# A change to a kernel

A Trainium2 kernel in raw Bass. Each change is traced through the code before it is run; then its result is given, and at the end why.

## The inputs

From the reference program:

~~~python
kernel_name = 'mk_seq_preln_d1_jaxref_r8_72a439'
_drawn_inputs = setup_inputs
def setup_inputs(seed: int=0):
    np.random.seed(seed)
    _w = jnp.asarray
    def _L0_attn_setup():
        import jax, jax.numpy as jnp
        import numpy as np
        B, N, D = (4, 512, 128)
        H, F = (16, 128)
        HD = D // H
        key = jax.random.key(seed)
        k1, k2, k3, k4, k5 = jax.random.split(key, 5)
        x = jax.random.normal(k1, (B, N, D), dtype=jnp.float32)
        W_qkv = jax.random.normal(k2, (3 * D, D), dtype=jnp.float32) * np.sqrt(2.0 / D)
        proj = jax.random.normal(k3, (H, HD, F), dtype=jnp.float32) / np.sqrt(HD)
        W_out = jax.random.normal(k4, (D, D), dtype=jnp.float32) * np.sqrt(2.0 / D)
        b_out = jnp.zeros((D,), dtype=jnp.float32)
        return {'x': x, 'W_qkv': W_qkv, 'proj': proj, 'W_out': W_out, 'b_out': b_out}
    _L0_attn_in = _L0_attn_setup()
    def _L0_ffn_setup():
        import jax, jax.numpy as jnp
        import numpy as np
        EMBED_DIM = 128
        HIDDEN_DIM = 512
        NUM_EXPERTS = 8
        TOP_K = 2
        key = jax.random.key(seed)
        ks = jax.random.split(key, 4)
        std1 = float(np.sqrt(2.0 / EMBED_DIM))
        std2 = float(np.sqrt(2.0 / HIDDEN_DIM))
        x = jax.random.normal(ks[0], (1, 256, EMBED_DIM), dtype=jnp.float32)
        w_router = jax.random.normal(ks[1], (EMBED_DIM, NUM_EXPERTS), dtype=jnp.float32) * 0.02
        w1 = jax.random.normal(ks[2], (NUM_EXPERTS, EMBED_DIM, HIDDEN_DIM), dtype=jnp.float32) * std1
        b1 = jnp.zeros((NUM_EXPERTS, HIDDEN_DIM), dtype=jnp.float32)
        w2 = jax.random.normal(ks[3], (NUM_EXPERTS, HIDDEN_DIM, EMBED_DIM), dtype=jnp.float32) * std2
        b2 = jnp.zeros((NUM_EXPERTS, EMBED_DIM), dtype=jnp.float32)
        return {'x': x, 'w_router': w_router, 'w1': w1, 'b1': b1, 'w2': w2, 'b2': b2}
    _L0_ffn_in = _L0_ffn_setup()
    _d = {'L0_attn_x': _L0_attn_in['x'], 'L0_attn_W_qkv': _L0_attn_in['W_qkv'], 'L0_attn_proj': _L0_attn_in['proj'], 'L0_attn_W_out': _L0_attn_in['W_out'], 'L0_attn_b_out': _L0_attn_in['b_out'], 'L0_ffn_w_router': _L0_ffn_in['w_router'], 'L0_ffn_w1': _L0_ffn_in['w1'], 'L0_ffn_b1': _L0_ffn_in['b1'], 'L0_ffn_w2': _L0_ffn_in['w2'], 'L0_ffn_b2': _L0_ffn_in['b2']}
    _x0 = _d['L0_attn_x']
    _d['L0_attn_x'] = jax.random.normal(jax.random.fold_in(jax.random.key(seed), 1), (8, 256, 128), dtype=_x0.dtype)
    del _x0
    return _d
def setup_inputs(seed=0):
    import zlib
    import numpy as np
    out = dict(_drawn_inputs(seed))
    spreads = {'L0_attn_b_out': (0.0, 0.1), 'L0_ffn_b1': (0.0, 0.377), 'L0_ffn_b2': (0.0, 0.378)}
    factors = {}
    for name, (base, spread) in spreads.items():
        noise = np.random.default_rng([zlib.crc32(name.encode()), seed]).standard_normal(out[name].shape)
        drawn = base * np.exp(spread * noise) if base else spread * noise
        out[name] = jnp.asarray(drawn.astype(out[name].dtype))
    for name, factor in factors.items():
        out[name] = (out[name] * factor).astype(out[name].dtype)
    return out
~~~

## The kernel

This version passes the check below. Parts that the changes do not touch are left out, as marked.

~~~python
import math
from contextlib import ExitStack
import concourse.bass as bass
from concourse import mybir
F32 = mybir.dt.float32
F32R = mybir.dt.float32r
BF16 = mybir.dt.bfloat16
U32 = mybir.dt.uint32
I32 = mybir.dt.int32
ALU = mybir.AluOpType
ACT = mybir.ActivationFunctionType
AX = mybir.AxisListType
P = 128
D = 128
B, N = 8, 256
T = B * N // P
TPB = N // P
H, HD, F = 16, 8, 128
G = 4
HG = H // G
KS = 97
U = 16
RING = 4
FR = 8
SLOT = 16
CH = 4
TC = T // CH
E, HID = 8, 512
C = HID // P
EPS = 1e-5
WARM_UP = 3
CONSTS = 5
RT = 4
NR = T // RT
ROW = 130
BT = 256
CAP = T * P + BT
NB = 23
TRASH = E * CAP
XG_ROWS = TRASH + BT
FAR = 1 << 20
XS = 6
WS = 4
YS = 4
GS = 3
GT = 512
TG = GT // P
NG = T // TG
CV = dict(expert=(0, E), base=(E, 2 * E), thr=(2 * E, 3 * E), one=(3 * E, 4 * E),
          blk=(4 * E, 4 * E + NB), blkrow=(4 * E + NB, 4 * E + 2 * NB))
CV_COLS = 4 * E + 2 * NB
def build(nc, x, wqkvT, proj3, woT, bout, wr, wcat, b1, b2, ident, upper, cvec, dest, xg, out):
    with ExitStack() as ctx:
        def sb(name, shape, dt=F32):
            return ctx.enter_context(nc.sbuf_tensor(name, shape, dt))
        def ps(name, shape):
            return ctx.enter_context(nc.psum_tensor(name, shape, F32))
        def sem(name):
            return ctx.enter_context(nc.semaphore(name))
        ident_s = sb("ident_s", [P, P])
        wqkvT_s = sb("wqkvT_s", [D, 3 * D])
        woT_s = sb("woT_s", [D, D])
        bout_s = sb("bout_s", [P, D])
        proj_st = sb("proj_st", [KS, H * F], F32R)
        wr_s = sb("wr_s", [D, E])
        w_raw = sb("w_raw", [P, 2, 2, HID])
        w1 = sb("w1", [P, E, 2, HID], F32R)
        w2 = sb("w2", [P, E, C, 2, D], F32R)
        b1_s = sb("b1_s", [P, E, C])
        b2_s = sb("b2_s", [E, D])
        upper_s = sb("upper_s", [P, P])
        upper_b = sb("upper_b", [P, P], BF16)
        ones_b = sb("ones_b", [P, P], BF16)
        cv = sb("cv", [P, CV_COLS])
        dest_s = sb("dest_s", [P, T], U32)
        fill = sb("fill", [P, 2, ROW])
        half_neg = sb("half_neg", [P, TC])
        warm = sb("warm", [P, 1])
        x_all = sb("x_all", [P, T, D])
        stats = sb("stats", [P, T, 6])
        mv = sb("mv", [P, T, 2])
        rstd = sb("rstd", [P, T])
        qk_hi = sb("qk_hi", [D, 2, T * P], F32R)
        qk_lo = sb("qk_lo", [D, 2, T * P], F32R)
        v_all = sb("v_all", [P, T, D])
        v_z = sb("v_z", [P, 2, TPB, H, 2 * SLOT])
        stack = sb("stack", [P, 2, G, 2, N], F32R)
        exps = sb("exps", [P, RING, 512])
        feats = sb("feats", [P, FR, 512])
        kvT = sb("kvT", [P, 2 * F])
        kv_z = sb("kv_z", [F, H, 2 * SLOT])
        atT = sb("atT", [P, 2 * N])
        rden = sb("rden", [P, TPB * H])
        attn = sb("attn", [P, TPB, D])
        attnT = sb("attnT", [D, N])
        stats2 = sb("stats2", [P, TPB, 6])
        mv2 = sb("mv2", [P, TPB, 2])
        rstd2 = sb("rstd2", [P, TPB])
        xn2 = sb("xn2", [P, 2, 2, RT, ROW])
        xn2T = sb("xn2T", [D, 2, N])
        lmax = sb("lmax", [P, T])
        ls = sb("ls", [P, T, E])
        lexp = sb("lexp", [P, T, E])
        lsum = sb("lsum", [P, T])
        top8 = sb("top8", [P, T, 8])
        etop = sb("etop", [P, T, 2])
        topi = sb("topi", [P, T, 8], U32)
        topf = sb("topf", [P, T, 2])
        chosen = sb("chosen", [P, T, 2, E])
        mask = sb("mask", [P, T, E], BF16)
        run = sb("run", [P, NR, E], BF16)
        part = sb("part", [P, E])
        rank_s = sb("rank_s", [P, RT, E])
        prod = sb("prod", [P, RT, 2, E])
        posf = sb("posf", [P, T, 2])
        posu = sb("posu", [P, T, 2], U32)
        nblk = sb("nblk", [P, E])
        upto = sb("upto", [P, E])
        eblk = sb("eblk", [P, NB])
        first = sb("first", [P, NB])
        rowf = sb("rowf", [P, NB])
        rowi = sb("rowi", [P, NB], I32)
        ei = sb("ei", [P, NB], I32)
        b1_blk = sb("b1_blk", [P, WS, C])
        endi = sb("endi", [P, E], I32)
        xn = feats[:, 0:2, :].rearrange("p k (j d) -> p k j d", d=D)
        proj_raw = feats[0:KS - 1, 4:8, :].rearrange("p a n -> p (a n)")
        xnT = exps[:, 0:2, :]
        st_f = stack[:].bitcast(F32)
        w1_f = w1[:].bitcast(F32)
        spare = w_raw[:].rearrange("p a b n -> p (a b n)")
        taken = [0]
        def of_spare(n):
            taken[0] += n
            assert taken[0] <= 4 * HID
            return spare[:, taken[0] - n:taken[0]]
# ... lines 137 to 140 left out
        over = of_spare(E * E).rearrange("p (e j) -> p e j", e=E)
        past = of_spare(NB * E).rearrange("p (k e) -> p k e", e=E)
        pastn = of_spare(NB * E).rearrange("p (k e) -> p k e", e=E)
        st_flat = stack[:].rearrange("p k g s n -> p (k g s n)")
        w1_slot = [st_flat[:, k * 2 * HID:(k + 1) * 2 * HID].rearrange("p (h n) -> p h n", h=2) for k in range(WS)]
# ... lines 146 to 153 left out
        x_lo = [lo_flat[:, 2 * GT * GS + BT * k:2 * GT * GS + BT * (k + 1)] for k in range(WS)]
        y_sum = [exps[:, k, 0:BT].rearrange("p (j d) -> p j d", d=D) for k in range(YS)]
        y_out = [exps[:, k, BT:2 * BT].rearrange("p (j d) -> p j d", d=D) for k in range(YS)]
        gate_T = exps[0:E]
        x_g = x_all[:].rearrange("p (g t) d -> p g (t d)", t=TG)
        x_b = x_all[:].rearrange("p (b j) d -> p b (j d)", j=TPB)
        def cvec_of(name):
            return cv[:, CV[name][0]:CV[name][1]]
# ... lines 162 to 182 left out
        ln_veps = sem("ln_veps")
        ln_rstd = sem("ln_rstd")
        ln_xn = sem("ln_xn")
        xb_done = sem("xb_done")
        xnT_ps = sem("xnT_ps")
        xnT_sb = sem("xnT_sb")
        qk_mm = sem("qk_mm")
        v_mm = sem("v_mm")
        hi_done = sem("hi_done")
        lo_done = sem("lo_done")
        v_done = sem("v_done")
        feat_mm = sem("feat_mm")
        exp_done = sem("exp_done")
        feat_done = sem("feat_done")
        feat_used = sem("feat_used")
        vz_done = sem("vz_done")
        kvT_sb = sem("kvT_sb")
        kvz_ps = sem("kvz_ps")
        kvz_sb = sem("kvz_sb")
        atT_sb = sem("atT_sb")
        atok_ps = sem("atok_ps")
        den_done = sem("den_done")
        rden_done = sem("rden_done")
        attn_done = sem("attn_done")
        attnT_ps = sem("attnT_ps")
        attnT_sb = sem("attnT_sb")
        y_mm = sem("y_mm")
        x1_done = sem("x1_done")
        l2_stats = sem("l2_stats")
        l2_mv = sem("l2_mv")
        l2_veps = sem("l2_veps")
        l2_rstd = sem("l2_rstd")
        l2_xn = sem("l2_xn")
        xn2T_ps = sem("xn2T_ps")
        xn2T_sb = sem("xn2T_sb")
        logit_mm = sem("logit_mm")
        whi_done = sem("whi_done")
        wlo_done = sem("wlo_done")
        ones_done = sem("ones_done")
        route = sem("route")
        shifted = sem("shifted")
        topped = sem("topped")
        lexp_done = sem("lexp_done")
        mask_done = sem("mask_done")
        rank_mm = sem("rank_mm")
        rank_done = sem("rank_done")
        pos_done = sem("pos_done")
        gates_done = sem("gates_done")
        run_done = sem("run_done")
        dest_set = sem("dest_set")
        xn2_twice = sem("xn2_twice")
        sent = [sem("sent_first"), sem("sent_second")]
        count_mm = sem("count_mm")
        list_done = sem("list_done")
        ends_done = sem("ends_done")
        fill_set = sem("fill_set")
        filled = sem("filled")
        base_in = sem("base_in")
        gate_done = sem("gate_done")
        gateT_ps = sem("gateT_ps")
        gateT_sb = sem("gateT_sb")
        bias_mm = sem("bias_mm")
        bias_done = sem("bias_done")
        w1_in = [sem(f"w1_in_{s}") for s in range(WS)]
        xg_in = [sem(f"xg_in_{s}") for s in range(XS)]
        xT_mm = sem("xT_mm")
        xhi_done = sem("xhi_done")
        xlo_done = sem("xlo_done")
        hid_mm = sem("hid_mm")
        gelu_done = sem("gelu_done")
        ghi_act = sem("ghi_act")
        ghi_dve = sem("ghi_dve")
        glo_done = sem("glo_done")
        down_mm = sem("down_mm")
        ysum_done = sem("ysum_done")
        yout_done = sem("yout_done")
        y_sent = [sem(f"y_sent_{s}") for s in range(YS)]
        stack_in = [sem("stack_in_even"), sem("stack_in_odd")]
        stack_first = [sem(f"stack_first_{g}") for g in range(G)]
        def xnT_bank(c):
            return x_ps if c % 2 == 0 else kv_ps
        def tiles_of(r):
            return r * RT, (r + 1) * RT
        block = ctx.enter_context(nc.Block())
        @block.sync
        def _(sp):
            xt = x.rearrange("(t p) d -> p t d", p=P)
            sp.dma_start(x_all[:, 0:TC, :], xt[:, 0:TC, :]).then_inc(x_in[0], 16)
            sp.dma_start(ident_s[:], ident).then_inc(first_in, 16)
            sp.dma_start(wqkvT_s[:], wqkvT).then_inc(first_in, 16)
            sp.dma_start(x_all[:, TC:2 * TC, :], xt[:, TC:2 * TC, :]).then_inc(x_in[1], 16)
            sp.dma_start(x_all[:, 2 * TC:T, :], xt[:, 2 * TC:T, :]).then_inc(x_in[2], 16)
            sp.dma_start(proj_raw, proj3).then_inc(projw_in, 16)
            for k in range(2):
                sp.dma_start(w_raw[:, k, :, :], wcat[k]).then_inc(w_in[k], 16)
            hi_v = qk_hi[:].bitcast(F32).rearrange("p s (b n) -> p s b n", n=N)
            lo_v = qk_lo[:].bitcast(F32).rearrange("p s (b n) -> p s b n", n=N)
            def stack_batch(b):
                k = b % 2
                for g in range(G):
                    there = stack_first[g] if b == 0 else stack_in[k]
                    rows = slice(32 * g, 32 * g + 32)
                    for at, src in ((0, hi_v), (32, lo_v), (64, hi_v)):
                        sp.dma_start(st_f[at:at + 32, k, g, :, :], src[rows, :, b, :]).then_inc(there, 16)
            sp.dma_start(woT_s[:], woT).then_inc(consts_in, 16)
            sp.dma_start(bout_s[:], bout).then_inc(consts_in, 16)
            sp.dma_start(wr_s[:], wr).then_inc(consts_in, 16)
            sp.dma_start(b1_s[:], b1).then_inc(consts_in, 16)
            sp.dma_start(b2_s[:], b2).then_inc(consts_in, 16)
            sp.dma_start(upper_s[:], upper).then_inc(route_in, 16)
            sp.dma_start(cv[:], cvec).then_inc(route_in, 16)
            sp.dma_start(dest_s[:], dest).then_inc(route_in, 16)
            sp.wait_ge(fill_set, 1)
            sp.dma_start(xg[TRASH:TRASH + BT, :].rearrange("(p j) w -> p j w", j=2), fill[:]).then_inc(filled, 16)
            sp.wait_ge(hi_done, 1)
            sp.wait_ge(lo_done, 1)
            stack_batch(0)
            stack_batch(1)
            for b in range(2, B):
                sp.wait_ge(feat_mm, (b - 1) * U)
                sp.wait_ge(hi_done, b // 2 + 1)
                sp.wait_ge(lo_done, b // 2 + 1)
                stack_batch(b)
                sp.wait_ge(wlo_done, 2 * (b - 1))
                sp.dma_start(w_raw[:, b % 2, :, :], wcat[b]).then_inc(w_in[b % 2], 16)
            sp.wait_ge(feat_mm, B * U)
            sp.wait_ge(ends_done, 1)
            sp.wait_ge(wlo_done, 2 * E)
            sp.wait_ge(vz_done, 2 * B)
            def w1_of(k):
                s = k % WS
                if k >= WS:
                    sp.wait_ge(hid_mm, C * (k - WS + 1))
                    sp.wait_ge(gelu_done, C * (k - WS + 1))
                e = sp.value_load(ei[0:1, k:k + 1], min_val=0, max_val=E - 1)
                sp.dma_start(w1_slot_f[s], w1_f[:, bass.ds(e, 1), :, :]).then_inc(w1_in[s], 16)
                sp.dma_start(b1_blk[:, s, :], b1_s[:, bass.ds(e, 1), :]).then_inc(w1_in[s], 16)
            def rows_of(k):
                s = k % XS
                if k >= XS:
                    sp.wait_ge(yout_done, 2 * (k - XS + 1))
                    sp.wait_ge(y_sent[(k - XS) % YS], 32 * ((k - XS) // YS + 1))
                row = sp.value_load(rowi[0:1, k:k + 1], min_val=0, max_val=TRASH)
                sp.dma_start(xgs[:, s, :, :], xg[bass.ds(row, BT), :].rearrange("(j p) w -> p j w", p=P)
                             ).then_inc(xg_in[s], 16)
            for e in range(E):
                row = sp.value_load(endi[0:1, e:e + 1], min_val=0, max_val=TRASH)
                sp.dma_start(xg[bass.ds(row, BT), :].rearrange("(p j) w -> p j w", j=2), fill[:]).then_inc(filled, 16)
            sp.wait_ge(list_done, 2)
            for k in range(2):
                w1_of(k)
            ov = out.rearrange("(t p) d -> p t d", p=P)
            sp.wait_ge(sent[0], 16 * T)
            sp.wait_ge(sent[1], 16 * T)
            sp.wait_ge(filled, 16 * (E + 1))
            for k in range(2):
                rows_of(k)
            sp.wait_ge(bias_done, NG)
            sp.dma_start(ov, x_all[:]).then_inc(base_in, 16)
            for k in range(2, WS):
                w1_of(k)
                rows_of(k)
            for k in range(WS, NB):
                rows_of(k)
                w1_of(k)
            sp.wait_ge(base_in, 16)
            for s in range(YS):
                sp.wait_ge(y_sent[s], 32 * ((NB - s + YS - 1) // YS))
        @block.gpsimd
        def _(pool):
            pool.memset(half_neg[:], -0.5).then_inc(pool_set, 1)
            pool.memset(fill[:], 0.0).then_inc(pool_set, 1)
            pool.wait_ge(pool_set, 2)
            pool.memset(proj_st[96:97, :].bitcast(F32), 1.0).then_inc(ones_set, 1)
            pool.wait_ge(ones_set, 1)
            pool.memset(fill[:].bitcast(U32)[:, :, D], FAR).then_inc(fill_set, 1)
            pool.wait_ge(fill_set, 1)
            for c in range(CH):
                ts = slice(c * TC, (c + 1) * TC)
                pool.wait_ge(ln_mv, TC * (c + 1))
                pool.tensor_scalar(rstd[:, ts], mv[:, ts, 1], EPS, None, ALU.add).then_inc(ln_veps, 1)
                pool.wait_ge(ln_veps, c + 1)
                pool.tensor_tensor(rstd[:, ts], rstd[:, ts], half_neg[:], ALU.pow).then_inc(ln_rstd, 1)
            pool.wait_ge(ln_rstd, CH)
            for k in range(2):
                pool.memset(st_f[96:97, k].rearrange("p g s n -> p (g s n)"), 1.0).then_inc(ones_set, 1)
                pool.wait_ge(ones_set, k + 2)
            pool.memset(v_z[:], 0.0).then_inc(pool_set, 1)
            pool.memset(kv_z[:], 0.0).then_inc(pool_set, 1)
            pool.wait_ge(pool_set, 4)
            ones_at = v_z[:].rearrange("p k j (s l h) c -> p l (k j s) h c", s=2, l=2)
            for l in range(2):
                pool.memset(ones_at[:, l, :, :, SLOT * l + HD], 1.0).then_inc(pool_set, 1)
            v_src = v_all[:].rearrange("p (b j) (s l h d) -> p b l (j s) h d", j=TPB, s=2, l=2, h=HG)
            def v_z_of(b):
                pool.wait_ge(v_done, b // 2 + 1)
                if b >= 2:
                    pool.wait_ge(feat_used, b * U - (2 * U - 8))
                dst = v_z[:, b % 2, :, :, :].rearrange("p j (s l h) c -> p l (j s) h c", s=2, l=2)
                for l in range(2):
                    pool.tensor_copy(dst[:, l, :, :, SLOT * l:SLOT * l + HD], v_src[:, b, l]).then_inc(vz_done, 1)
            def norm_of(b):
                pool.wait_ge(l2_mv, 2 * b + 2)
                pool.tensor_scalar(rstd2[:], mv2[:, :, 1], EPS, None, ALU.add).then_inc(l2_veps, 1)
                pool.wait_ge(l2_veps, b + 1)
                pool.tensor_tensor(rstd2[:], rstd2[:], half_neg[:, 0:TPB], ALU.pow).then_inc(l2_rstd, 1)
                pool.wait_ge(l2_rstd, b + 1)
                k, at = b // 2 % 2, TPB * (b % 2)
                if b >= 4:
                    pool.wait_ge(xn2T_ps, b - 3)
                    pool.wait_ge(xn2_twice, b - 3)
                    for c in range(2):
                        pool.wait_ge(sent[c], 16 * RT * (b // 2 - 1))
                for j in range(TPB):
                    t = b * TPB + j
                    pool.tensor_scalar(xn2[:, k, 0, at + j, 0:D], x_all[:, t, :], mv2[:, j, 0:1], rstd2[:, j:j + 1],
                                       ALU.subtract, ALU.mult).then_inc(l2_xn, 1)
                ts = dest_s[:, b * TPB:(b + 1) * TPB]
                for c in range(2):
                    pool.tensor_copy(xn2_u[:, k, c, at:at + TPB, D], ts).then_inc(dest_set, 1)
            def w_lo_of(e):
                pool.wait_ge(whi_done, 2 * e + 2)
                pool.tensor_tensor(w1[:, e, 1, :], w_raw[:, e % 2, 0, :], w1_f[:, e, 0, :],
                                   ALU.subtract).then_inc(wlo_done, 1)
                pool.tensor_tensor(w2[:, e, :, 1, :], w_raw[:, e % 2, 1, :].rearrange("p (c d) -> p c d", d=D),
                                   w2[:, e, :, 0, :].bitcast(F32), ALU.subtract).then_inc(wlo_done, 1)
            def send(r, c):
                t0, t1 = tiles_of(r)
                pool.wait_ge(gates_done, r + 1)
                pool.wait_ge(pos_done, r + 1)
                pool.wait_ge(dest_set, 4 * (r + 1))
                if c:
                    pool.wait_ge(xn2_twice, 2 * (r + 1))
                else:
                    pool.wait_ge(l2_xn, t1)
                for t in range(t0, t1):
                    pool.indirect_dma_start(out=xg, out_offset=bass.IndirectOffsetOnAxis(posu[:, t, c:c + 1], 0),
                                            in_=xn2[:, r % 2, c, t - t0, :], in_offset=None, bounds_check=XG_ROWS - 1,
                                            oob_is_err=False).then_inc(sent[c], 16)
            v_z_of(0)
            for b in range(B):
                if b + 1 < B:
                    v_z_of(b + 1)
                if b >= 2:
                    norm_of(b - 2)
                if b == 0:
                    pool.wait_ge(consts_in, 16 * CONSTS)
                    pool.wait_ge(ln_xn, T)
                    pool.tensor_tensor(x_all[:], x_all[:],
                                       bout_s[:].rearrange("p (o d) -> p o d", o=1).to_broadcast((P, T, D)),
                                       ALU.add).then_inc(xb_done, 1)
                if b >= 4:
                    send((b - 4) // 2, b % 2)
                w_lo_of(b)
            norm_of(B - 2)
            send(NR - 2, 0)
            norm_of(B - 1)
            send(NR - 2, 1)
            send(NR - 1, 0)
            send(NR - 1, 1)
            pool.wait_ge(base_in, 16)
            for k in range(NB):
                s = k % YS
                if k:
                    pool.wait_ge(y_sent[(k - 1) % YS], 32 * ((k - 1) // YS + 1))
                for j in range(2):
                    pool.wait_ge(yout_done, 2 * k + j + 1)
                    pool.indirect_dma_start(out=out, out_offset=bass.IndirectOffsetOnAxis(
                        xgs_u[:, k % XS, j, D:D + 1], 0), in_=y_out[s][:, j, :], in_offset=None, bounds_check=T * P - 1,
                        oob_is_err=False, compute_op=ALU.add).then_inc(y_sent[s], 16)
        @block.vector
        def _(dve):
            def stats_of(c):
                for t in range(c * TC, (c + 1) * TC):
                    dve.bn_stats(stats[:, t, :], x_all[:, t, :]).then_inc(ln_stats, 1)
                dve.wait_ge(ln_stats, (c + 1) * TC)
                for t in range(c * TC, (c + 1) * TC):
                    dve.bn_aggr(mv[:, t, :], stats[:, t, :]).then_inc(ln_mv, 1)
            def norm_of(c):
                dve.wait_ge(ln_rstd, c + 1)
                if c >= 2:
                    dve.wait_ge(xnT_ps, c - 1)
                for j in range(TC):
                    t = c * TC + j
                    dve.tensor_scalar(xn[:, c % 2, j, :], x_all[:, t, :], mv[:, t, 0:1], rstd[:, t:t + 1],
                                      ALU.subtract, ALU.mult).then_inc(ln_xn, 1)
            def lo_of(c):
                dve.wait_ge(hi_done, c + 1)
                cs = slice(c * TC * P, (c + 1) * TC * P)
                dve.tensor_tensor(qk_lo[:, :, cs], feat_ps[:, 2 * (c % 2):2 * (c % 2) + 2, :],
                                  qk_hi[:, :, cs].bitcast(F32), ALU.subtract).then_inc(lo_done, 1)
            dve.memset(atT[:], 0.0).then_inc(zeros_set, 1)
            dve.memset(ones_b[:], 1.0).then_inc(ones_done, 1)
            dve.wait_ge(x_in[0], 16)
            stats_of(0)
            dve.wait_ge(x_in[1], 16)
            stats_of(1)
            norm_of(0)
            dve.wait_ge(x_in[2], 16)
            stats_of(2)
            norm_of(1)
            stats_of(3)
            norm_of(2)
            lo_of(0)
            norm_of(3)
            lo_of(1)
            dve.wait_ge(proj_split, 1)
            dve.tensor_tensor(proj_st[64:96, :], proj_raw[64:96, :], proj_st[64:96, :].bitcast(F32),
                              ALU.subtract).then_inc(proj_split, 1)
            lo_of(2)
            lo_of(3)
            dve.wait_ge(route_in, 3 * 16)
            dve.tensor_copy(upper_b[:], upper_s[:]).then_inc(ones_done, 1)
            by_head = mix_ps[:].rearrange("p (t c) -> p t c", c=SLOT)
            def l2_stats_of(b):
                dve.wait_ge(x1_done, b + 1)
                for j in range(TPB):
                    dve.bn_stats(stats2[:, j, :], x_all[:, b * TPB + j, :]).then_inc(l2_stats, 1)
            def l2_mv_of(b):
                dve.wait_ge(l2_stats, b * 2 + 2)
                for j in range(TPB):
                    dve.bn_aggr(mv2[:, j, :], stats2[:, j, :]).then_inc(l2_mv, 1)
            def den_of(b):
                dve.wait_ge(atok_ps, b + 1)
                dve.tensor_scalar(rden[:], by_head[:, :, HD], 1e-8, None, ALU.add).then_inc(den_done, 1)
            def rden_of(b):
                dve.wait_ge(den_done, b + 1)
                dve.reciprocal(rden[:], rden[:]).then_inc(rden_done, 1)
            def attn_of(b):
                dve.wait_ge(rden_done, b + 1)
                dve.tensor_tensor(attn[:].rearrange("p j (h d) -> p (j h) d", d=HD), by_head[:, :, 0:HD],
                                  rden[:].rearrange("p (t o) -> p t o", o=1).to_broadcast((P, TPB * H, HD)),
                                  ALU.mult).then_inc(attn_done, 1)
            def x1_of(b):
                dve.wait_ge(y_mm, b + 1)
                dve.tensor_tensor(x_b[:, b, :], mix_ps[:, 0:TPB * D], x_b[:, b, :], ALU.add).then_inc(x1_done, 1)
            steps = 0
            def link(ins):
                nonlocal steps
                steps += 1
                ins.then_inc(route, 1)
            def linked():
                dve.wait_ge(route, steps)
            def over_experts(a, n):
                return a.rearrange("p (t o) -> p t o", o=1).to_broadcast((P, n, E))
            def lmax_of(r):
                t0, t1 = tiles_of(r)
                dve.wait_ge(logit_mm, (r + 1) * RT // TPB)
                link(dve.tensor_reduce(lmax[:, t0:t1], logit_ps[:, t0:t1, :], AX.X, ALU.max))
            def shift_of(r):
                t0, t1 = tiles_of(r)
                linked()
                dve.tensor_tensor(ls[:, t0:t1, :], logit_ps[:, t0:t1, :], over_experts(lmax[:, t0:t1], RT),
                                  ALU.subtract).then_inc(shifted, 1)
            def top_of(r):
                t0, t1 = tiles_of(r)
                dve.wait_ge(shifted, r + 1)
                for t in range(t0, t1):
                    ins = dve.max(top8[:, t, :], ls[:, t, :])
                ins.then_inc(topped, 1)
            def top_index_of(r):
                t0, t1 = tiles_of(r)
                dve.wait_ge(topped, r + 1)
                for t in range(t0, t1):
                    ins = dve.max_index(topi[:, t, :], top8[:, t, :], ls[:, t, :])
                link(ins)
            def topf_of(r):
                t0, t1 = tiles_of(r)
                linked()
                link(dve.tensor_copy(topf[:, t0:t1, :], topi[:, t0:t1, 0:2]))
            def chosen_of(r):
                t0, t1 = tiles_of(r)
                linked()
                en = cvec_of("expert").rearrange("p (o e) -> p o e", o=1).to_broadcast((P, 2 * RT, E))
                tf = topf[:, t0:t1, :].rearrange("p t (c o) -> p (t c) o", o=1).to_broadcast((P, 2 * RT, E))
                link(dve.tensor_tensor(chosen[:, t0:t1].rearrange("p t c e -> p (t c) e"), en, tf, ALU.is_equal))
            def mask_of(r):
                t0, t1 = tiles_of(r)
                linked()
                dve.tensor_tensor(mask[:, t0:t1, :], chosen[:, t0:t1, 0, :], chosen[:, t0:t1, 1, :],
                                  ALU.add).then_inc(mask_done, 1)
            def run_of(r):
                t0, t1 = tiles_of(r)
                dve.wait_ge(mask_done, r + 1)
                by_e = mask[:, t0:t1, :].rearrange("p t e -> p e t")
                link(dve.tensor_reduce(part[:], by_e, AX.X, ALU.add))
                linked()
                if r == 0:
                    dve.tensor_copy(run[:, 0, :], part[:]).then_inc(run_done, 1)
                else:
                    dve.wait_ge(run_done, r)
                    dve.tensor_tensor(run[:, r, :], run[:, r - 1, :], part[:], ALU.add).then_inc(run_done, 1)
            def rank_of(r):
                t0, t1 = tiles_of(r)
                dve.wait_ge(rank_mm, r + 1)
                base = cvec_of("base").rearrange("p (o e) -> p o e", o=1).to_broadcast((P, RT, E))
                dve.tensor_tensor(rank_s[:], rank_ps[:, t0:t1, :], base, ALU.add).then_inc(rank_done, 1)
            def prod_of(r):
                t0, t1 = tiles_of(r)
                dve.wait_ge(rank_done, r + 1)
                rank = rank_s[:].rearrange("p t (o e) -> p t o e", o=1).to_broadcast((P, RT, 2, E))
                link(dve.tensor_tensor(prod[:], chosen[:, t0:t1], rank, ALU.mult))
            def pos_of(r):
                t0, t1 = tiles_of(r)
                linked()
                link(dve.tensor_reduce(posf[:, t0:t1, :], prod[:], AX.X, ALU.add))
            def posu_of(r):
                t0, t1 = tiles_of(r)
                linked()
                dve.tensor_copy(posu[:, t0:t1, :], posf[:, t0:t1, :]).then_inc(pos_done, 1)
            def lsum_of(r):
                t0, t1 = tiles_of(r)
                dve.wait_ge(lexp_done, 2 * r + 2)
                link(dve.tensor_reduce(lsum[:, t0:t1], lexp[:, t0:t1, :], AX.X, ALU.add))
            def rsum_of(r):
                t0, t1 = tiles_of(r)
                linked()
                link(dve.reciprocal(lsum[:, t0:t1], lsum[:, t0:t1]))
            def gates_of(r):
                t0, t1 = tiles_of(r)
                linked()
                if r >= 2:
                    for c in range(2):
                        dve.wait_ge(sent[c], 16 * RT * (r - 1))
                rs = lsum[:, t0:t1].rearrange("p (t o) -> p t o", o=1).to_broadcast((P, RT, 2))
                dve.tensor_tensor(xn2[:, r % 2, :, :, D + 1].rearrange("p c t -> p t c"), etop[:, t0:t1, :], rs, ALU.mult).then_inc(gates_done, 1)
            before = {9: lmax_of, 10: shift_of, 11: top_of, 12: top_index_of, 13: topf_of, 14: chosen_of, 15: mask_of}
# ... lines 610 to 671 left out
            cnt = mix_ps[:, 0:E]
            thr = cvec_of("thr").rearrange("p (o j) -> p o j", o=1).to_broadcast((P, E, E))
            link(dve.tensor_tensor(over, cnt.rearrange("p (e o) -> p e o", o=1).to_broadcast((P, E, E)), thr,
                                   ALU.is_gt))
            dve.tensor_tensor(endi[:], cnt, cvec_of("base"), ALU.add).then_inc(ends_done, 1)
            linked()
            link(dve.tensor_reduce(nblk[:], over, AX.X, ALU.add))
            linked()
            link(dve.tensor_tensor_scan(upto[:], cvec_of("one"), nblk[:], 0.0, ALU.mult, ALU.add))
            linked()
            stop = upto[:].rearrange("p (o e) -> p o e", o=1).to_broadcast((P, NB, E))
            number = cvec_of("blk").rearrange("p (k o) -> p k o", o=1).to_broadcast((P, NB, E))
            link(dve.tensor_tensor(past, stop, number, ALU.is_le))
            linked()
            link(dve.tensor_reduce(eblk[:], past, AX.X, ALU.add))
            link(dve.tensor_tensor(pastn, past, stop, ALU.mult))
            linked()
# ... lines 689 to 691 left out
            link(dve.scalar_tensor_tensor(out=rowf[:], in0=first[:], scalar=-float(BT), in1=cvec_of("blkrow"),
                                          op0=ALU.mult, op1=ALU.add))
            linked()
            link(dve.scalar_tensor_tensor(out=rowf[:], in0=eblk[:], scalar=float(CAP), in1=rowf[:], op0=ALU.mult,
                                          op1=ALU.add))
            linked()
            dve.tensor_scalar(rowi[:], rowf[:], float(TRASH), None, ALU.min).then_inc(list_done, 1)
# ... lines 699 to 701 left out
            for g in range(NG):
                dve.wait_ge(bias_mm, g + 1)
                dve.tensor_tensor(x_g[:, g, :], feat_ps[:, g, :], x_g[:, g, :], ALU.add).then_inc(bias_done, 1)
            def x_lo_of(k):
                dve.wait_ge(xhi_done, k + 1)
                if k >= WS:
                    dve.wait_ge(hid_mm, C * (k - WS + 1))
                dve.tensor_tensor(x_lo[k % WS], xT_ps[k % 2][:, 0:BT], x_hi[k % WS].bitcast(F32),
                                  ALU.subtract).then_inc(xlo_done, 1)
            def gel_hi_of(k):
                dve.wait_ge(gelu_done, C * k + 2)
                if k >= GS:
                    dve.wait_ge(down_mm, k - GS + 1)
                dve.tensor_copy(gel_hi[k % GS][:, 0, :], gel[k % GS][:, 0, :]).then_inc(ghi_dve, 1)
            def gel_lo_of(k, a):
                if a:
                    dve.wait_ge(ghi_act, k + 1)
                else:
                    dve.wait_ge(ghi_dve, k + 1)
                dve.tensor_tensor(gel_lo[k % GS][:, a, :], gel[k % GS][:, a, :], gel_hi[k % GS][:, a, :].bitcast(F32),
                                  ALU.subtract).then_inc(glo_done, 1)
            def y_of(k):
                s = k % YS
                dve.wait_ge(ysum_done, 2 * k + 2)
                if k >= YS:
                    dve.wait_ge(y_sent[s], 32 * (k // YS))
                for j in range(2):
                    dve.scalar_tensor_tensor(out=y_out[s][:, j, :], in0=y_ps[k % 2][:, j, D:2 * D],
                                             scalar=xgs[:, k % XS, j, D + 1:D + 2], in1=y_sum[s][:, j, :],
                                             op0=ALU.mult, op1=ALU.add).then_inc(yout_done, 1)
            x_lo_of(0)
            x_lo_of(1)
            for k in range(NB):
                gel_hi_of(k)
                gel_lo_of(k, 0)
                if k + 2 < NB:
                    x_lo_of(k + 2)
                gel_lo_of(k, 1)
                if k >= 2:
                    y_of(k - 2)
            y_of(NB - 2)
            y_of(NB - 1)
        @block.scalar
        def _(act):
            def xnT_of(c):
                act.wait_ge(xnT_ps, c + 1)
                if c >= 2:
                    act.wait_ge(v_mm, c - 1)
                act.copy(xnT[:, c % 2, :], xnT_bank(c)[:]).then_inc(xnT_sb, 1)
            def hi_of(c):
                act.wait_ge(qk_mm, c + 1)
                act.copy(qk_hi[:, :, c * TC * P:(c + 1) * TC * P],
                         feat_ps[:, 2 * (c % 2):2 * (c % 2) + 2, :]).then_inc(hi_done, 1)
            def v_of(c):
                act.wait_ge(v_mm, c + 1)
                act.copy(v_all[:, c * TC:(c + 1) * TC, :],
                         mix_ps[:].rearrange("p (t d) -> p t d", d=D)).then_inc(v_done, 1)
# ... lines 759 to 770 left out
            def atT_of(b):
                act.wait_ge(feat_used, b * U + U)
                act.copy(atT[:], at_ps[:]).then_inc(atT_sb, 1)
            def attnT_of(b):
                act.wait_ge(attnT_ps, b + 1)
                act.copy(attnT[:], at_ps[:, 0:N]).then_inc(attnT_sb, 1)
            def xn2T_of(b):
                act.wait_ge(xn2T_ps, b + 1)
                if b >= 2:
                    act.wait_ge(logit_mm, b - 1)
                act.copy(xn2T[:, b % 2, :], x_ps[:, N:2 * N]).then_inc(xn2T_sb, 1)
            def xn2_twice_of(b):
                k, at = b // 2 % 2, TPB * (b % 2)
                act.wait_ge(l2_xn, 2 * b + 2)
                if b >= 4:
                    act.wait_ge(sent[1], 16 * RT * (b // 2 - 1))
                act.copy(xn2[:, k, 1, at:at + TPB, 0:D], xn2[:, k, 0, at:at + TPB, 0:D]).then_inc(xn2_twice, 1)
            def lexp_of(r):
                t0, t1 = tiles_of(r)
                act.wait_ge(shifted, r + 1)
                act.activation(lexp[:, t0:t1, :], ls[:, t0:t1, :], ACT.Exp).then_inc(lexp_done, 1)
                act.wait_ge(topped, r + 1)
                act.activation(etop[:, t0:t1, :], top8[:, t0:t1, 0:2], ACT.Exp).then_inc(lexp_done, 1)
# ... lines 794 to 840 left out
            def x_hi_of(k):
                act.wait_ge(xT_mm, k + 1)
                if k >= WS:
                    act.wait_ge(hid_mm, C * (k - WS + 1))
                act.copy(x_hi[k % WS], xT_ps[k % 2][:, 0:BT]).then_inc(xhi_done, 1)
            def y_hi_of(k):
                s = k % YS
                act.wait_ge(down_mm, k + 1)
                if k >= YS:
                    act.wait_ge(yout_done, 2 * (k - YS + 1))
                for j in range(2):
                    act.activation(y_sum[s][:, j, :], y_ps[k % 2][:, j, 0:D], ACT.Copy,
                                   scale=xgs[:, k % XS, j, D + 1:D + 2]).then_inc(ysum_done, 1)
            x_hi_of(0)
            x_hi_of(1)
            for k in range(NB):
                if k >= GS:
                    act.wait_ge(glo_done, 2 * (k - GS + 1))
                for c in range(C):
                    act.wait_ge(hid_mm, C * k + 2 * (c // 2) + 2)
                    half = slice((c % 2) * BT, (c % 2 + 1) * BT)
                    act.activation(gel[k % GS][:, c // 2, half], feat_ps[:, 2 * (k % 2) + c // 2, half],
                                   ACT.Gelu_apprx_tanh, bias=b1_blk[:, k % WS, c:c + 1]).then_inc(gelu_done, 1)
                if k + 2 < NB:
                    x_hi_of(k + 2)
                act.wait_ge(gelu_done, C * k + C)
# ... lines 867 to 869 left out
                if k >= 2:
                    y_hi_of(k - 2)
            y_hi_of(NB - 2)
            y_hi_of(NB - 1)
        @block.tensor
        def _(pe):
# ... lines 876 to 879 left out
            def xnT_of(c):
                pe.wait_ge(ln_xn, TC * (c + 1))
                if c >= 2:
                    pe.wait_ge(xnT_sb, c - 1)
                for j in range(TC):
                    mm = pe.transpose(xnT_bank(c)[:, j * P:(j + 1) * P], xn[:, c % 2, j, :], ident_s[:])
                mm.then_inc(xnT_ps, 1)
            def qk_of(c):
                pe.wait_ge(xnT_sb, c + 1)
                if c >= 2:
                    pe.wait_ge(lo_done, c - 1)
                for s in range(2):
                    mm = pe.matmul(feat_ps[:, 2 * (c % 2) + s, :], wqkvT_s[:, s * D:(s + 1) * D], xnT[:, c % 2, :],
                                   start=True, stop=True)
                mm.then_inc(qk_mm, 1)
            def v_of(c):
                if c:
                    pe.wait_ge(v_done, c)
                for j in range(TC):
                    mm = pe.matmul(mix_ps[:, j * D:(j + 1) * D], xnT[:, c % 2, j * P:(j + 1) * P],
                                   wqkvT_s[:, 2 * D:3 * D], start=True, stop=True)
                mm.then_inc(v_mm, 1)
# ... lines 902 to 914 left out
            def feature(k, u):
                bank = u % RING
                if u < 8:
                    g, j = u // 2, u % 2
                    mm = pe.matmul(feat_ps[:, bank, :], stack[0:KS, k, g, 1, j * P:(j + 1) * P],
                                   proj_st[:, g * 512:(g + 1) * 512], start=True, stop=True)
                else:
                    for h in (2 * (u - 8), 2 * (u - 8) + 1):
                        mm = pe.matmul(feat_ps[:, bank, (h % 2) * N:(h % 2 + 1) * N],
                                       proj_st[:, h * F:(h + 1) * F], stack[0:KS, k, h // HG, 0, :],
                                       start=True, stop=True)
                mm.then_inc(feat_mm, 1)
            def kv_round(k, u):
                g, j = u // 2, u % 2
                for h in range(HG):
                    mm = pe.matmul(kv_ps[32 * h:32 * h + 32, (g // 2) * F:(g // 2 + 1) * F],
                                   v_z[:, k, j, HG * g + h, :], feats[:, u, h * F:(h + 1) * F],
                                   start=(g % 2 == 0 and j == 0), stop=(g % 2 == 1 and j == 1))
                mm.then_inc(feat_used, 1)
            def attn_round(g):
                for h in range(HG):
                    mm = pe.matmul(at_ps[32 * h:32 * h + 32, (g // 2) * N:(g // 2 + 1) * N],
                                   kv_z[:, HG * g + h, :], feats[:, 2 * g + h // 2, (h % 2) * N:(h % 2 + 1) * N],
                                   start=(g % 2 == 0), stop=(g % 2 == 1))
                mm.then_inc(feat_used, 2)
            def atok_of(b):
                pe.wait_ge(atT_sb, b + 1)
                for j in range(TPB):
                    for s in range(2):
                        mm = pe.transpose(mix_ps[:, (2 * j + s) * P:(2 * j + s + 1) * P],
                                          atT[:, s * N + j * P:s * N + (j + 1) * P], ident_s[:])
                mm.then_inc(atok_ps, 1)
            def attnT_of(b):
                pe.wait_ge(attn_done, b + 1)
                for j in range(TPB):
                    mm = pe.transpose(at_ps[:, j * P:(j + 1) * P], attn[:, j, :], ident_s[:])
                mm.then_inc(attnT_ps, 1)
            def y_of(b):
                pe.wait_ge(attnT_sb, b + 1)
                for j in range(TPB):
                    mm = pe.matmul(mix_ps[:, j * D:(j + 1) * D], attnT[:, j * P:(j + 1) * P], woT_s[:],
                                   start=True, stop=True)
                mm.then_inc(y_mm, 1)
            def xn2T_of(b):
                pe.wait_ge(l2_xn, b * 2 + 2)
                if b:
                    pe.wait_ge(xn2T_sb, b)
                for j in range(TPB):
                    mm = pe.transpose(x_ps[:, N + j * P:N + (j + 1) * P], xn2[:, b // 2 % 2, 0, TPB * (b % 2) + j, 0:D],
                                      ident_s[:])
                mm.then_inc(xn2T_ps, 1)
            def logits_of(b):
                pe.wait_ge(xn2T_sb, b + 1)
                for j in range(TPB):
                    mm = pe.matmul(logit_ps[:, b * TPB + j, :], xn2T[:, b % 2, j * P:(j + 1) * P], wr_s[:],
                                   start=True, stop=True)
                mm.then_inc(logit_mm, 1)
            def ranks_of(r):
                t0, t1 = tiles_of(r)
                pe.wait_ge(mask_done, r + 1)
                pe.matmul(rank_ps[:, t0:t1, :], upper_b[:], mask[:, t0:t1, :], start=True, stop=False)
                if r:
                    pe.wait_ge(run_done, r)
                    earlier = run[:, r - 1, :].rearrange("p (o e) -> p o e", o=1).to_broadcast((P, RT, E))
                    pe.matmul(rank_ps[:, t0:t1, :], ones_b[:], earlier, start=False, stop=False)
                for s in range(1, RT):
                    mm = pe.matmul(rank_ps[:, t0 + s:t1, :], ones_b[:], mask[:, t0:t1 - s, :], start=False,
                                   stop=(s == RT - 1))
                mm.then_inc(rank_mm, 1)
# ... lines 984 to 1051 left out
            for g in range(NG):
                if g >= 2:
                    pe.wait_ge(gateT_sb, g - 1)
                for t in range(TG):
                    mm = pe.transpose((kv_ps, at_ps)[g % 2][0:E, t * P:(t + 1) * P], gate[:, g * TG + t, :], ident_s[:])
                mm.then_inc(gateT_ps, 1)
            for g in range(NG):
                pe.wait_ge(gateT_sb, g + 1)
                for t in range(TG):
                    mm = pe.matmul(feat_ps[:, g, t * P:(t + 1) * P], gate_T[:, g, t * P:(t + 1) * P], b2_s[:],
                                   start=True, stop=True)
                mm.then_inc(bias_mm, 1)
            pe.wait_ge(list_done, 2)
            def x_of(k):
                s = k % XS
                pe.wait_ge(xg_in[s], 16 * (k // XS + 1))
                if k >= 2:
                    pe.wait_ge(xlo_done, k - 1)
                for j in range(2):
                    mm = pe.transpose(xT_ps[k % 2][:, j * P:(j + 1) * P], xgs[:, s, j, 0:D], ident_s[:])
                mm.then_inc(xT_mm, 1)
# ... lines 1073 to 1089 left out
                pe.wait_ge(ghi_dve, k + 1)
                pe.wait_ge(glo_done, 2 * k + 2)
                if k >= 2:
                    pe.wait_ge(yout_done, 2 * (k - 1))
                for j in range(2):
                    for c in range(C):
                        at = slice((c % 2) * BT + j * P, (c % 2) * BT + (j + 1) * P)
                        pe.matmul(y_ps[k % 2][:, j, :], gel_hi[k % GS][:, c // 2, at], w2_v[:, e, c, :],
                                  start=(c == 0), stop=False)
                        mm = pe.matmul(y_ps[k % 2][:, j, 0:D], gel_lo[k % GS][:, c // 2, at], w2_v[:, e, c, 0:D],
                                       start=False, stop=(c == C - 1))
                mm.then_inc(down_mm, 1)
            x_of(0)
            x_of(1)
            for k in range(NB):
                up(k)
                if k + 2 < NB:
                    x_of(k + 2)
                if k >= 2:
                    down(k - 2)
            down(NB - 2)
            down(NB - 1)
_OUT = (B, N, D)
def kernel(L0_attn_x, L0_attn_W_qkv, L0_attn_proj, L0_attn_W_out, L0_attn_b_out, L0_ffn_w_router,
           L0_ffn_w1, L0_ffn_b1, L0_ffn_w2, L0_ffn_b2):
    import numpy as np
    import concourse.bacc as bacc
    from concourse.bass_utils import run_bass_kernel_spmd
    proj = np.asarray(L0_attn_proj)
    proj3 = np.zeros((3, HG, HD, G, HG, F), proj.dtype)
    for j in range(HG):
        proj3[:, j, :, :, j, :] = proj.reshape(G, HG, HD, F)[:, j].transpose(1, 0, 2)
    w1 = np.asarray(L0_ffn_w1)
    w2 = np.asarray(L0_ffn_w2).reshape(E, C, P, D).transpose(0, 2, 1, 3).reshape(E, P, C * D)
    cvec = np.zeros((P, CV_COLS), np.float32)
    for name, row in (("expert", np.arange(E)), ("base", CAP * np.arange(E)), ("thr", BT * np.arange(E)),
                      ("one", np.ones(E)), ("blk", np.arange(NB)), ("blkrow", BT * np.arange(NB))):
        cvec[:, CV[name][0]:CV[name][1]] = row
    dest = (np.arange(P)[:, None] + P * np.arange(T)[None, :]).astype(np.uint32)
    arrays = {
        "x": np.asarray(L0_attn_x).reshape(T * P, D),
        "wqkvT": np.asarray(L0_attn_W_qkv).T,
        "proj3": proj3.reshape(96, H * F),
        "woT": np.asarray(L0_attn_W_out).T.reshape(2, 2, HG, HD, D).transpose(0, 2, 1, 3, 4).reshape(D, D),
        "bout": np.tile(np.asarray(L0_attn_b_out).reshape(1, D), (P, 1)),
        "wr": np.asarray(L0_ffn_w_router),
        "wcat": np.stack([w1, w2], axis=2),
        "b1": np.asarray(L0_ffn_b1).reshape(E, C, P).transpose(2, 0, 1),
        "b2": np.asarray(L0_ffn_b2),
        "ident": np.eye(P, dtype=np.float32),
        "upper": np.triu(np.ones((P, P), np.float32), 1),
        "cvec": cvec,
        "dest": dest,
    }
    arrays = {k: np.ascontiguousarray(v) for k, v in arrays.items()}
    nc = bacc.Bacc("TRN2", target_bir_lowering=False, num_devices=1)
    args = [nc.dram_tensor(k, v.shape, mybir.dt.from_np(v.dtype), kind="ExternalInput").ap() for k, v in arrays.items()]
    out = nc.dram_tensor("out", (T * P, D), F32, kind="ExternalOutput").ap()
    xg = nc.dram_tensor("xg", (XG_ROWS, ROW), F32, kind="Internal").ap()
    build(nc, *args, xg, out)
    r = run_bass_kernel_spmd(nc, [arrays], core_ids=[0])
    return r.results[0]["out"].reshape(B, N, D)
~~~

## The check

Each version is built for the chip and then run in the instruction-level simulator with its race detector on. The run must end, and the outputs must be finite and agree with the reference within bounds. A version can fail by a data race, a semaphore race, a deadlock, NaN or inf, wrong values, a read of memory that it has not written, or a refusal by the build. The simulator fills memory that was never written with NaN and refuses most reads of bytes that still belong to an earlier tile.

## Change 1, to the kernel above

~~~diff
--- before.py
+++ after.py
@@ -49,7 +49,7 @@
 CV = dict(expert=(0, E), base=(E, 2 * E), thr=(2 * E, 3 * E), one=(3 * E, 4 * E),
           blk=(4 * E, 4 * E + NB), blkrow=(4 * E + NB, 4 * E + 2 * NB))
 CV_COLS = 4 * E + 2 * NB
-def build(nc, x, wqkvT, proj3, woT, bout, wr, wcat, b1, b2, ident, upper, cvec, dest, xg, out):
+def build(nc, x, wqkvT, proj3, woT, bout, wr, wcat, b1, b2, ident, upper, cvec, dest, xg, odd, out):
     with ExitStack() as ctx:
         def sb(name, shape, dt=F32):
             return ctx.enter_context(nc.sbuf_tensor(name, shape, dt))
@@ -74,6 +74,7 @@
         cv = sb("cv", [P, CV_COLS])
         dest_s = sb("dest_s", [P, T], U32)
         fill = sb("fill", [P, 2, ROW])
+        zero_row = sb("zero_row", [P, D])
         half_neg = sb("half_neg", [P, TC])
         warm = sb("warm", [P, 1])
         x_all = sb("x_all", [P, T, D])
@@ -238,6 +239,9 @@
         fill_set = sem("fill_set")
         filled = sem("filled")
         base_in = sem("base_in")
+        zeros_in = sem("zeros_in")
+        zero_set = sem("zero_set")
+        merged = sem("merged")
         gate_done = sem("gate_done")
         gateT_ps = sem("gateT_ps")
         gateT_sb = sem("gateT_sb")
@@ -305,6 +309,9 @@
                 stack_batch(b)
                 sp.wait_ge(wlo_done, 2 * (b - 1))
                 sp.dma_start(w_raw[:, b % 2, :, :], wcat[b]).then_inc(w_in[b % 2], 16)
+            sp.wait_ge(zero_set, 1)
+            sp.dma_start(odd.rearrange("(p t) d -> p t d", p=P), zero_row[:].rearrange("p (o d) -> p o d", o=1)
+                         .to_broadcast((P, T, D))).then_inc(zeros_in, 16)
             sp.wait_ge(feat_mm, B * U)
             sp.wait_ge(ends_done, 1)
             sp.wait_ge(wlo_done, 2 * E)
@@ -345,13 +352,17 @@
             for k in range(WS, NB):
                 rows_of(k)
                 w1_of(k)
+            sp.wait_ge(merged, 16)
             sp.wait_ge(base_in, 16)
+            sp.wait_ge(zeros_in, 16)
             for s in range(YS):
                 sp.wait_ge(y_sent[s], 32 * ((NB - s + YS - 1) // YS))
         @block.gpsimd
         def _(pool):
             pool.memset(half_neg[:], -0.5).then_inc(pool_set, 1)
             pool.memset(fill[:], 0.0).then_inc(pool_set, 1)
+            pool.memset(zero_row[:], 0.0).then_inc(zero_set, 1)
+            pool.wait_ge(zero_set, 1)
             pool.wait_ge(pool_set, 2)
             pool.memset(proj_st[96:97, :].bitcast(F32), 1.0).then_inc(ones_set, 1)
             pool.wait_ge(ones_set, 1)
@@ -441,15 +452,20 @@
             send(NR - 1, 0)
             send(NR - 1, 1)
             pool.wait_ge(base_in, 16)
+            pool.wait_ge(zeros_in, 16)
             for k in range(NB):
                 s = k % YS
-                if k:
-                    pool.wait_ge(y_sent[(k - 1) % YS], 32 * ((k - 1) // YS + 1))
+                if k >= 2:
+                    pool.wait_ge(y_sent[(k - 2) % YS], 32 * ((k - 2) // YS + 1))
                 for j in range(2):
                     pool.wait_ge(yout_done, 2 * k + j + 1)
-                    pool.indirect_dma_start(out=out, out_offset=bass.IndirectOffsetOnAxis(
+                    pool.indirect_dma_start(out=(out, odd)[k % 2], out_offset=bass.IndirectOffsetOnAxis(
                         xgs_u[:, k % XS, j, D:D + 1], 0), in_=y_out[s][:, j, :], in_offset=None, bounds_check=T * P - 1,
                         oob_is_err=False, compute_op=ALU.add).then_inc(y_sent[s], 16)
+            for s in range(YS):
+                pool.wait_ge(y_sent[s], 32 * ((NB - s + YS - 1) // YS))
+            pool.dma_start(out.rearrange("(q t) d -> q (t d)", t=TG), odd.rearrange("(q t) d -> q (t d)", t=TG),
+                           accum_op=ALU.add, max_dma_last_dim=4096).then_inc(merged, 16)
         @block.vector
         def _(dve):
             def stats_of(c):
@@ -1145,7 +1161,8 @@
     nc = bacc.Bacc("TRN2", target_bir_lowering=False, num_devices=1)
     args = [nc.dram_tensor(k, v.shape, mybir.dt.from_np(v.dtype), kind="ExternalInput").ap() for k, v in arrays.items()]
     out = nc.dram_tensor("out", (T * P, D), F32, kind="ExternalOutput").ap()
+    odd = nc.dram_tensor("odd", (T * P, D), F32, kind="Internal").ap()
     xg = nc.dram_tensor("xg", (XG_ROWS, ROW), F32, kind="Internal").ap()
-    build(nc, *args, xg, out)
+    build(nc, *args, xg, odd, out)
     r = run_bass_kernel_spmd(nc, [arrays], core_ids=[0])
     return r.results[0]["out"].reshape(B, N, D)
~~~

### Trace

1. The diff, in order.
 - `build` takes a new DRAM argument `odd`.
 - New SBUF tensor `zero_row` [128, 128] fp32.
 - New semaphores `zeros_in`, `zero_set`, `merged`.
 - The sync queue waits `zero_set` ≥ 1 and fills `odd` from a broadcast of `zero_row`, incrementing `zeros_in`.
 - The sync tail waits for `merged` and `zeros_in`.
 - GpSimd clears `zero_row`, and later waits `zeros_in`.
 - The wait on block k-1 becomes a wait on block k-2, and the destination alternates between `out` and `odd`.
 - After the loop GpSimd waits for every `y_sent` and issues one accumulating DMA from `odd` into `out`.
 - The host allocates `odd`, (2048, 128), and passes it.

2. Argument order. `args` follows `arrays`, ending at `dest`; then come `xg, odd, out`, matching the new signature. The names bind correctly.

3. SBUF space. `zero_row` adds 512 bytes per partition.
 - The large tensors are `w1` 32768, `w2` 32768, `qk_hi` 16384, `qk_lo` 16384, `stack` 16384, `feats` 16384, and seven of 8192 (`proj_st`, `w_raw`, `x_all`, `v_all`, `v_z`, `exps` and, at 8320, `xn2`). Together these give 188544.
 - The remaining printed tensors, from `ident_s` to `endi`, come to 21264, so the old total is 209808.
 - With the new 512 the total is 210320, against about 208 KiB. That leaves about 2500 bytes.
 - Rounding small tensors up to 32 bytes costs a few hundred at most.
 
 The omitted lines may hold further views such as `xgs` and `gate`; the printed tensors fit.

4. Who writes `zero_row` before its first read? `pool.memset(zero_row[:], 0.0).then_inc(zero_set, 1)` covers all 128 partitions and 128 columns. The reader waits `sp.wait_ge(zero_set, 1)`. One increment exists, so only that memset can meet the wait. The memset sits at the head of the GpSimd program with no earlier wait, so it cannot be held up.

5. Does the fill reach all of `odd`? `odd.rearrange("(p t) d -> p t d", p=P)` gives [128, 16, 128], and the source is `zero_row` repeated T = 16 times. That covers 2048 rows of 128. A repeated source is allowed; the destination names each element once. Each descriptor moves 512 bytes and each of 16 engines gets about 128 of them, far under the limit the Trainium skill gives for sync-queue DMAs in "DMA: Bandwidth & Descriptors". The fill cannot read past its source.

6. Is the fill ordered before the first add into `odd`? GpSimd runs `pool.wait_ge(zeros_in, 16)` before the loop, and `zeros_in` has this single DMA of 16, so the wait means the whole fill landed. The fill is issued after the sync loop over b and before `feat_mm` ≥ 128. It depends only on `zero_set`, so no cycle with GpSimd arises.

7. Can two adds now meet on the same row? The token's two experts put one row in each of two blocks, and those blocks may be neighbours.
 - k=0 adds into `out`, k=1 into `odd`: no wait between them, different tensors.
 - k=2 (`out`) waits `y_sent[0]` ≥ 32, which is block 0 complete.
 - k=3 (`odd`) waits `y_sent[1]` ≥ 32, block 1.
 - k=11 waits `y_sent[1]` ≥ 32·(9//4+1) = 96, the third block on that slot (1, 5, 9).
 - k=22 waits `y_sent[0]` ≥ 32·6 = 192, block 20.
 
 Blocks of equal parity are therefore chained. The skill's DMA page warns that an accumulate loses any write landing between its read and write; the chain removes that case across blocks.

8. What of j=0 and j=1 inside one block? They go to one destination without a wait between them. A block's 256 rows are one expert's rows starting at `rowi[k]`, and a token's two choices are different experts, so token indices within a block are distinct. Padding rows carry `FAR` = 1<<20, above `bounds_check` = 2047, and are dropped. The two halves touch disjoint rows.

9. Can a `y_sent` wait be met by the wrong block, now that two blocks are in flight? Blocks k and k-1 use different semaphores of the four. The next user of slot s after block k-4 is block k, and GpSimd waited for k-4 before issuing block k-2, hence before k. So all 32 of k-4 arrive before any of k. The thresholds remain unambiguous for every waiter, including `rows_of`, which asks for block k-6, and `y_of`, which asks 32·(k//4).

10. Are the operands of an add held long enough? `y_out[s]` is rewritten by `y_of(k)` only after `y_sent[s]` ≥ 32·(k//4), meaning block k-4 has finished reading. The index column `xgs_u[:, k % XS, ...]` is overwritten by `rows_of(k+6)`, which waits for block k's 32. Neither lifetime relied on the removed k-1 wait.

11. The merge. The GpSimd tail waits:
 - s=0: 32·(26//4) = 192, blocks 0 to 20, six of them.
 - s=1: 192, blocks 1 to 21.
 - s=2: 192, blocks 2 to 22.
 - s=3: 32·5 = 160, blocks 3 to 19.
 
 All 23 blocks are covered, so both tensors are quiet. `base_in` was waited before the loop, so the base of `out` is in place.

12. Is the merge legal and complete? Accumulation during DMA is tied to GpSimd, its issuer here. Both sides are [512, 512] fp32 in DRAM; each row is 2048 bytes and 512 elements, below the 2048-element accumulate limit. Every element is named once, both views use the same mapping, and no cast occurs. `max_dma_last_dim=4096` is not below a row's 512 elements or 2048 bytes.

13. The sync tail. `merged` ≥ 16 comes after all `rows_of` and `w1_of` calls, and the merge needs nothing from sync past that point, so there is no cycle. The output is base + even blocks + odd blocks, only a change of fp32 addition order.

14. The riskiest new access is an add overlapping its neighbour block; the alternating destination and `if k >= 2` wait close it. The merge is closed by the four final waits. Remaining doubt lies in the unseen allocations and builder handling of the DRAM accumulate. The forecast is a pass.

Verdict before the run: it passes the check (chance of passing: 85 in 100).

### Result

The version passed the check. It also gave the right result on a Trainium2 chip.

## Why change 1 passed

A near version was refused by the build:

~~~text
AssertionError: dma_start(accum_op=add): each DMA descriptor would accumulate 16384 source elements, over the DGE compute engine's limit of 2048 (NEURON_ISA_TPB_DMA_MAX_CCE_ELEMENT); on TRN2 such a descriptor aborts, hangs or returns wrong sums. Pass max_dma_last_dim=8192 (bytes) or smaller to split the rows.
  line 1165, in kernel: build(nc, *args, xg, odd, out)
  line 360, in build: @block.gpsimd
  line 466, in _: pool.dma_start(out.rearrange("(p t) d -> p (t d)", p=P), odd.rearrange("(p t) d -> p (t d)", p=P),
~~~

From that version to this one:

~~~diff
--- before.py
+++ after.py
@@ -363,4 +363,5 @@
             pool.memset(fill[:], 0.0).then_inc(pool_set, 1)
             pool.memset(zero_row[:], 0.0).then_inc(zero_set, 1)
+            pool.wait_ge(zero_set, 1)
             pool.wait_ge(pool_set, 2)
             pool.memset(proj_st[96:97, :].bitcast(F32), 1.0).then_inc(ones_set, 1)
@@ -464,6 +465,6 @@
             for s in range(YS):
                 pool.wait_ge(y_sent[s], 32 * ((NB - s + YS - 1) // YS))
-            pool.dma_start(out.rearrange("(p t) d -> p (t d)", p=P), odd.rearrange("(p t) d -> p (t d)", p=P),
-                           accum_op=ALU.add).then_inc(merged, 16)
+            pool.dma_start(out.rearrange("(q t) d -> q (t d)", t=TG), odd.rearrange("(q t) d -> q (t d)", t=TG),
+                           accum_op=ALU.add, max_dma_last_dim=4096).then_inc(merged, 16)
         @block.vector
         def _(dve):
~~~

The easiest place to break was the final merge of `odd` into `out`. The near version refused to build there: its views `"(p t) d -> p (t d)"` gave rows of 16·128 = 2048 elements, exactly the limit, yet the message counts "16384 source elements" per descriptor. So the row of the view does not bound a descriptor. 16384 is 2048·128/16, likely because rows contiguous on both sides are merged and then shared over 16 engines.

The line that keeps the merge right is `accum_op=ALU.add, max_dma_last_dim=4096`: 4096 bytes are 1024 fp32 elements, under 2048. The message asks for 8192 bytes or smaller. The limit stands in the message and, as the greatest element count of the accumulate unit, in the Trainium skill's "DMA: Bandwidth & Descriptors". The regrouped view with `t=TG` and the added `pool.wait_ge(zero_set, 1)` also differ; the message does not concern that wait, and whether the view would build without the cap is not run.

The adds themselves stay safe. Two blocks in flight go to different tensors through `(out, odd)[k % 2]`, blocks of equal parity are chained by the wait on `y_sent[(k - 2) % YS]`, and the merge follows the waits on all four `y_sent`. The skill's rule on accumulating DMAs requires that order.

The trace in hindsight. The forecast was right. Steps 7 and 11 decide it for the adds: the thresholds 96, 192 and 160 recount.

Step 12 closes the real risk by a wrong reason: "each row is 2048 bytes and 512 elements, below the 2048-element accumulate limit". The near version's rows held 2048 elements and were counted as 16384; the cap of 4096 bytes, or 1024 elements, is the remedy that the message names.

Step 6 is false in "It depends only on `zero_set`": the fill stands behind the sync loop's waits, up to `feat_mm` ≥ 96 and `wlo_done` ≥ 12. GpSimd meets `zeros_in` only after all its `w_lo_of` calls, so no cycle follows.

The result settles the doubts on space, left open over unseen allocations, and on the builder's handling of the DRAM accumulate.

To carry over. When an accumulating DMA between contiguous DRAM tensors is added, bound the elements per descriptor by an explicit byte cap such as `max_dma_last_dim`, not by the row of the view, since 2048-element rows here were counted as 16384.
